# A change to a kernel

A Trainium2 kernel in Tile for eight cores. Each change is traced through the code before it is run; then its result is given, and at the end why.

## The inputs

From the reference program:

~~~python
kernel_name = 'mk_perceiver_d1_seqx_r4_138c11'
~~~

The reference program's inputs, by name, type and shape, before any split over the cores:

~~~text
x: bfloat16 [32, 64, 256]
ctx_1024: bfloat16 [32, 1601, 256]
L0_xattn_Wq: bfloat16 [256, 256]
L0_xattn_bq: bfloat16 [256]
L0_xattn_Wk: bfloat16 [256, 256]
L0_xattn_bk: bfloat16 [256]
L0_xattn_Wv: bfloat16 [256, 256]
L0_xattn_bv: bfloat16 [256]
L0_xattn_Wp: bfloat16 [256, 256]
L0_xattn_bp: bfloat16 [256]
L0_attn_attn_circuit_params: bfloat16 [16, 16]
L0_attn_ffn_circuit_params: bfloat16 [16]
L0_attn_w1: bfloat16 [1024, 16]
L0_attn_b1: bfloat16 [1024]
L0_attn_w2: bfloat16 [256, 1024]
L0_attn_b2: bfloat16 [256]
L0_attn_gamma1: bfloat16 [256]
L0_attn_beta1: bfloat16 [256]
L0_attn_gamma2: bfloat16 [256]
L0_attn_beta2: bfloat16 [256]
L0_ffn_sg: bfloat16 [704, 256]
L0_ffn_su: bfloat16 [704, 256]
L0_ffn_sd: bfloat16 [256, 704]
L0_ffn_rg: bfloat16 [7, 704, 256]
L0_ffn_ru: bfloat16 [7, 704, 256]
L0_ffn_rd: bfloat16 [7, 256, 704]
L0_ffn_wr: bfloat16 [7, 256]
L0_ffn_rb: bfloat16 [7]
~~~

## The kernel

This version passes the check below.

~~~python
import collections
import math
import ml_dtypes
import numpy as np
import concourse.bass as bass
from concourse import mybir
FP = mybir.dt.float32
BF = mybir.dt.bfloat16
HF = mybir.dt.float16
I32 = mybir.dt.int32
U32 = mybir.dt.uint32
AF = mybir.ActivationFunctionType
OP = mybir.AluOpType
AX = mybir.AxisListType
PSUM = bass.MemoryType.PSUM
NB = 4
NK = 1601
NKF = NB * NK
D = 256
E = 8
I = 704
EPS = 1e-5
MAGIC = 12582912.0
SIN_SCALE = -6.2831845
SIN_BIAS = 1.570796
INV_2PI = 1.0 / (2 * math.pi)
Z_LO = 1e-30
Z_HI = 1e30
SHARD = ("core_a", "core_b", "hbm")
def input_shard_spec():
    return {"x": (SHARD, None, None), "ctx_1024": (SHARD, None, None)}
def key_tiles():
    tiles = []
    for b in range(NB):
        for t in range(13):
            tiles.append((b, t, b * NK + t * 128, 128 if t < 12 else NK - 12 * 128))
    return tiles
def kernel(tc, ins, outs):
    nc = tc.nc
    x = ins["x"]
    ctx = ins["ctx_1024"]
    out = outs[0]
    Wq, Wk, Wv, Wp = (ins["L0_xattn_W" + c] for c in "qkvp")
    bq, bv, bp = (ins["L0_xattn_b" + c] for c in "qvp")
    eye = np.eye(128)
    mask4 = 4.0 * (np.arange(128)[:, None] // 16 == np.arange(8)[None, :])
    cb_np = eye.astype(ml_dtypes.bfloat16)
    ch_np = np.concatenate([eye, mask4], axis=1).astype(np.float16)
    cf_np = np.concatenate([eye, np.tile(np.arange(8)[None], (128, 1))], axis=1).astype(np.float32)
    ch_d = nc.inline_tensor(ch_np, name="const_hf")
    cb_d = nc.inline_tensor(cb_np, name="const_bf")
    cf_d = nc.inline_tensor(cf_np, name="const_fp")
    import contextlib
    with contextlib.ExitStack() as st:
        con = st.enter_context(tc.tile_pool(name="con", bufs=1))
        wk = st.enter_context(tc.tile_pool(name="wk", bufs=2))
        pp_s = st.enter_context(tc.tile_pool(name="pps", bufs=2, space=PSUM))
        pp_u = st.enter_context(tc.tile_pool(name="ppu", bufs=1, space=PSUM))
        pp = st.enter_context(tc.tile_pool(name="pp", bufs=3, space=PSUM))
        def PJ(dt=FP, n=512):
            return pp.tile([128, n], dt, tag="pj", name="pj")
        manual = {mybir.EngineType.PE, mybir.EngineType.Activation, mybir.EngineType.DVE, mybir.EngineType.Pool}
        st.enter_context(tc.manual_schedule(engines=manual))
        xt = con.tile([128, 2, D], BF, name="xt")
        nc.sync.dma_start(out=xt[:], in_=x[:, :, :].flatten().rearrange("(t p d) -> p t d", t=2, p=128))
        cb = con.tile([128, 128], BF, name="cb")
        nc.scalar.dma_start(out=cb[:], in_=cb_d[:, :])
        def load_sq(t, w, eng):
            eng.dma_start(out=t, in_=w[:, :].rearrange("(k p) c -> p k c", p=128))
            return t
        stage = [wk.tile([128, 1024], BF, name="PT", bufs=4)[:].rearrange("p (n k c) -> p n k c", n=2, k=2) for _ in range(2)]
        Wk_s = load_sq(stage[0][:, 0], Wk, nc.scalar)
        chc = con.tile([128, 136], HF, name="chc")
        nc.scalar.dma_start(out=chc[:], in_=ch_d[:, :])
        Wq_s = load_sq(stage[0][:, 1], Wq, nc.scalar)
        Wv_s = load_sq(stage[1][:, 0], Wv, nc.scalar)
        ident = cb[:, 0:128]
        identh = chc[:, 0:128]
        mask4c = chc[:, 128:136]
        def load_T(name, w):
            r, c = w.shape
            t = con.tile([128, c // 128, r], BF, name=name)
            nc.sync.dma_start_transpose(out=t[:], in_=w[:, :])
            return t
        bq_c = con.tile([128, 2], BF, name="bq_c")
        nc.scalar.dma_start(out=bq_c[:], in_=bq[:].rearrange("(k p) -> p k", p=128), allow_slow_non_contiguous=True)
        ctxf = ctx[:, :, :].flatten().rearrange("(n d) -> n d", d=D)
        ctxT = [wk.tile([128, 2, 1616], BF, name="ctxT", bufs=4) for b in range(NB)]
        coff = [0, 0, 0, 15]
        def load_ctx(b, lo, hi):
            r0 = b * NK - coff[b]
            nc.sync.dma_start_transpose(out=ctxT[b][:, :, lo:hi], in_=ctxf[r0 + lo : r0 + hi, :])
        load_ctx(0, 0, 400)
        load_ctx(0, 400, 1616)
        for b in range(1, NB):
            load_ctx(b, 0, 1616)
        Vp = con.tile([128, 52, 16, 17], HF, name="Vp")
        nc.vector.memset(Vp[:, :, :, 16:17], 1.0)
        halfpi = con.tile([128, 1], FP, name="halfpi")
        nc.gpsimd.memset(halfpi[:], SIN_BIAS)
        neghalf = con.tile([128, 1], FP, name="neghalf")
        nc.gpsimd.memset(neghalf[:], -0.5)
        ones_r = con.tile([1, 128], BF, name="ones_r")
        nc.gpsimd.memset(ones_r[:], 1.0)
        w2T = load_T("w2T", ins["L0_attn_w2"])
        GU = [con.tile([128, 2, 2 * I], BF, name=f"GU{e}") for e in range(6)]
        for e in range(2):
            t = wk.tile([128, 2, 1616], BF, name="ctxT", bufs=4)
            GU.append(t[:].rearrange("p k n -> p (k n)")[:, 0 : 4 * I].rearrange("p (k n) -> p k n", k=2))
        DT = con.tile([128, 6, E * D], BF, name="DT")
        rd = ins["L0_ffn_rd"][:, :, :].rearrange("e h i -> (e h) i")
        def load_down(e, f):
            nc.sync.dma_start_transpose(out=DT[:, 0:5, e * D : f * D], in_=rd[(e - 1) * D : (f - 1) * D, 0:640])
            nc.sync.dma_start_transpose(out=DT[:, 5:6, e * D : f * D], in_=rd[(e - 1) * D : (f - 1) * D, 576:704])
        for e in range(E):
            g = ins["L0_ffn_sg"][:, :] if e == 0 else ins["L0_ffn_rg"][e - 1]
            u = ins["L0_ffn_su"][:, :] if e == 0 else ins["L0_ffn_ru"][e - 1]
            nc.sync.dma_start_transpose(out=GU[e][:, :, 0:704], in_=g)
            nc.sync.dma_start_transpose(out=GU[e][:, :, 704:768], in_=u[640:704, :])
            nc.sync.dma_start_transpose(out=GU[e][:, :, 768:1408], in_=u[0:640, :])
            if e == 0:
                nc.sync.dma_start_transpose(out=DT[:, 0:5, 0:D], in_=ins["L0_ffn_sd"][:, 0:640])
                nc.sync.dma_start_transpose(out=DT[:, 5:6, 0:D], in_=ins["L0_ffn_sd"][:, 576:704])
            if e in (1, 4):
                load_down(e, 4 if e == 1 else 8)
        def transpose_to(dst, src, idn, eng, dt):
            ps = PJ(dt, 512 if dt == FP else 1024)
            k, m = src.shape
            nc.tensor.transpose(ps[:m, :k], src, idn[:k, :k])
            eng(dst, ps[:m, :k])
        vcopy = lambda o, i: nc.vector.tensor_copy(o, i)
        acopy = lambda o, i: nc.scalar.copy(o, i)
        def ln_stats(src, cycles=False):
            s6 = wk.tile([128, 6], FP, name="s6")
            nc.vector.bn_stats(out=s6[:], in_=src)
            mv = wk.tile([128, 2], FP, name="mv")
            nc.vector.bn_aggr(out=mv[:], in_=s6[:])
            ve = wk.tile([128, 1], FP, name="ve")
            nc.vector.tensor_scalar(
                out=ve[:], in0=mv[:, 1:2], scalar1=EPS, scalar2=4 * math.pi**2 if cycles else 1.0, op0=OP.add, op1=OP.mult
            )
            rs = wk.tile([128, 1], FP, name="rs")
            nc.gpsimd.tensor_tensor(out=rs[:], in0=ve[:], in1=neghalf[:], op=OP.pow)
            return mv, rs
        def normalize(dst, src, mv, rs):
            nc.vector.tensor_scalar(out=dst, in0=src, scalar1=mv[:, 0:1], scalar2=rs[:], op0=OP.subtract, op1=OP.mult)
        def square_T(name, src, eng):
            t = con.tile([128, 2, D], BF, name=name)
            ps = PJ(BF, 1024)
            for k in range(2):
                for ro in range(2):
                    nc.tensor.transpose(
                        ps[:, k * D + ro * 128 : k * D + (ro + 1) * 128], src[:, ro, k * 128 : (k + 1) * 128], ident
                    )
            eng(t[:].rearrange("p k r -> p (k r)"), ps[:, 0 : 2 * D])
            return t
        xnT = con.tile([128, 2, 256], HF, name="xnT")
        qT = con.tile([128, 2, 256], HF, name="qT")
        bq_f = con.tile([128, 2], FP, name="bq_f")
        Qbd = [con.tile([128, 2, 512], HF, name=f"Qbd{b}") for b in range(NB)]
        xs_ = [ln_stats(xt[:, tt, :]) for tt in range(2)]
        WkT = square_T("WkT", Wk_s, vcopy)
        WqT = square_T("WqT", Wq_s, acopy)
        def q_norm(tt):
            xn = wk.tile([128, D], HF, name="xn", bufs=1)
            normalize(xn[:], xt[:, tt, :], *xs_[tt])
            ps = PJ(HF, 1024)
            for k in range(2):
                nc.tensor.transpose(ps[:, k * 128 : (k + 1) * 128], xn[:, k * 128 : (k + 1) * 128], identh)
            nc.vector.tensor_copy(
                xnT[:, :, tt * 128 : (tt + 1) * 128], ps[:, 0:256].rearrange("p (k t) -> p k t", k=2)
            )
        def q_proj(tt, dc):
            ps = PJ()
            tk = slice(tt * 128, (tt + 1) * 128)
            for k in range(2):
                nc.tensor.matmul(
                    ps[:, 0:128], lhsT=WqT[:, k, dc * 128 : (dc + 1) * 128], rhs=xnT[:, k, tk],
                    start=k == 0, stop=k == 1,
                )
            if tt == 0:
                nc.vector.scalar_tensor_tensor(
                    out=Qbd[0][:, dc, :].rearrange("p (h q) -> p h q", h=8),
                    in0=ps[:, 0:64].unsqueeze(1).to_broadcast([128, 8, 64]), scalar=bq_f[:, dc : dc + 1],
                    in1=mask4c.unsqueeze(2).to_broadcast([128, 8, 64]), op0=OP.add, op1=OP.mult,
                )
            nc.vector.tensor_scalar(
                out=qT[:, dc, tk], in0=ps[:, 0:128], scalar1=bq_f[:, dc : dc + 1], scalar2=None, op0=OP.add
            )
        def q_blocks(b):
            for dc in range(2):
                nc.gpsimd.tensor_tensor(
                    out=Qbd[b][:, dc, :].rearrange("p (h q) -> p h q", h=8),
                    in0=qT[:, dc, b * 64 : (b + 1) * 64].unsqueeze(1).to_broadcast([128, 8, 64]),
                    in1=mask4c.unsqueeze(2).to_broadcast([128, 8, 64]),
                    op=OP.mult,
                )
        kT = con.tile([128, 2, 6404], HF, name="kT")
        tiles = key_tiles()
        Zall = con.tile([128, NB, 8], FP, name="Zall")
        x1 = con.tile([128, 2, D], FP, name="x1")
        OTs = {}
        Os = {}
        KC = [(0, 400), (400, 800), (800, 1200), (1200, 1601)]
        todo = collections.deque()
        for b in range(NB):
            for c in range(4):
                todo.append((b * NK + KC[c][0], 0, 4 * b + c))
        for i in range(0, 52, 2):
            todo.append((tiles[i][2], 1, i))
        todo = collections.deque(sorted(todo))
        def proj_k(j):
            b = j // 4
            lo, hi = KC[j % 4]
            o = coff[b]
            for dc in range(2):
                ps = PJ()
                for k in range(2):
                    nc.tensor.matmul(
                        ps[:, 0 : hi - lo], lhsT=WkT[:, k, dc * 128 : (dc + 1) * 128],
                        rhs=ctxT[b][:, k, o + lo : o + hi], start=k == 0, stop=k == 1,
                    )
                nc.vector.tensor_copy(kT[:, dc, b * NK + lo : b * NK + hi], ps[:, 0 : hi - lo])
        def proj_v(i):
            ps = PJ()
            for u in (i, i + 1):
                bb, _, off, m = tiles[u]
                off += coff[bb] - bb * NK
                for k in range(2):
                    nc.tensor.matmul(
                        ps[0:m, (u - i) * D : (u - i + 1) * D], lhsT=ctxT[bb][:, k, off : off + m], rhs=WvT[:, k, :],
                        start=k == 0, stop=k == 1,
                    )
            ms = [tiles[u][3] for u in (i, i + 1)]
            if ms[0] == ms[1]:
                nc.vector.tensor_copy(
                    Vp[0 : ms[0], i : i + 2, :, 0:16],
                    ps[0 : ms[0], 0 : 2 * D].rearrange("p (u h d) -> p u h d", u=2, h=16),
                )
            else:
                for u in range(2):
                    nc.vector.tensor_copy(
                        Vp[0 : ms[u], i + u, :, 0:16],
                        ps[0 : ms[u], u * D : (u + 1) * D].rearrange("p (h d) -> p h d", h=16),
                    )
        def project_until(key):
            while todo and todo[0][0] < key:
                _, kind, j = todo.popleft()
                (proj_v if kind else proj_k)(j)
        background = collections.deque()
        def advance():
            while background:
                try:
                    return next(background[0])
                except StopIteration:
                    background.popleft()
            return None
        def attention(safe, after_batch, project):
            U = None
            PT = {}
            def pv(i):
                nonlocal U
                b, t, off, m = tiles[i]
                if t == 0:
                    U = pp_u.tile([128, 512], FP, name="U")
                for hp in range(8):
                    nc.tensor.matmul(
                        U[:, hp * 34 : (hp + 1) * 34],
                        lhsT=PT[i][0:m, hp * 128 : (hp + 1) * 128],
                        rhs=Vp[0:m, i, 2 * hp : 2 * hp + 2, :].rearrange("p h d -> p (h d)"),
                        start=(t == 0 and hp == 0),
                        stop=t == 12,
                        skip_group_check=True,
                    )
                if t == 12:
                    normalise_heads(b, U)
                    after_batch(b)
            dg = None
            extra = 0
            for i in range(52):
                b, t, off, m = tiles[i]
                if safe and t == 0:
                    dg = row_max_shift(b)
                S = pp_s.tile([128, 1024], FP, name="S")
                for dc in range(2):
                    nc.tensor.matmul(
                        S[0:m, dc * 512 : (dc + 1) * 512], lhsT=kT[:, dc, off : off + m], rhs=Qbd[b][:, dc, :],
                        start=True, stop=not safe, skip_group_check=safe,
                    )
                    if safe:
                        for h4 in range(4):
                            hp = dc * 4 + h4
                            nc.tensor.matmul(
                                S[0:m, hp * 128 : (hp + 1) * 128], lhsT=ones_m[:, 0:m], rhs=dg[:, hp, :],
                                start=False, stop=True, skip_group_check=True,
                            )
                PT[i] = wk.tile([128, 1024], BF, name="PT", bufs=4)
                nc.scalar.activation(PT[i][0:m, :], S[0:m, :], AF.Exp)
                if project:
                    project_until(off + 128 * min(4, 2 + i // 4) + extra)
                if i > 0:
                    pv(i - 1)
                if advance() == "sin" and project:
                    extra += 256
                    project_until(off + 128 * 4 + extra)
            pv(51)
        proj_k(0)
        todo.popleft()
        q_norm(0)
        nc.vector.tensor_copy(bq_f[:], bq_c[:])
        q_proj(0, 0)
        q_proj(0, 1)
        WvT = square_T("WvT", Wv_s, acopy)
        q_norm(1)
        q_proj(1, 0)
        q_proj(1, 1)
        q_blocks(1)
        project_until(300)
        def row(name, v):
            t = con.tile([1, v.shape[0]], BF, name=name)
            nc.gpsimd.dma_start(out=t[:], in_=v[:].rearrange("(o n) -> o n", o=1))
            return t
        def bcast(name, v):
            t = con.tile([128, D], BF, name=name)
            nc.gpsimd.dma_start(out=t[:], in_=v[:].rearrange("(o n) -> o n", o=1).to_broadcast([128, D]))
            return t
        Wp_s = con.tile([128, 2, D], BF, name="Wp_s")
        load_sq(Wp_s[:], Wp, nc.gpsimd)
        bv_r = row("bv_r", bv)
        bp_r = row("bp_r", bp)
        w1_s = con.tile([128, 8, 16], BF, name="w1_s")
        nc.gpsimd.dma_start(out=w1_s[:], in_=ins["L0_attn_w1"][:, :].rearrange("(k p) c -> p k c", p=128))
        w1T = con.tile([17, 8, 128], BF, name="w1T")
        nc.gpsimd.dma_start(out=w1T[16:17, :, :], in_=ins["L0_attn_b1"][:].rearrange("(o k p) -> o k p", o=1, p=128))
        wr_s = con.tile([8, D], BF, name="wr_s")
        nc.gpsimd.dma_start(out=wr_s[0:7, :], in_=ins["L0_ffn_wr"][:, :])
        cf = con.tile([128, 136], FP, name="cf")
        nc.gpsimd.dma_start(out=cf[:], in_=cf_d[:, :])
        identf = cf[:, 0:128]
        iota = cf[:, 128:136]
        g1 = bcast("g1", ins["L0_attn_gamma1"])
        b1 = bcast("b1", ins["L0_attn_beta1"])
        g2 = bcast("g2", ins["L0_attn_gamma2"])
        b2 = bcast("b2", ins["L0_attn_beta2"])
        fb2_r = row("fb2_r", ins["L0_attn_b2"])
        rb_r = row("rb_r", ins["L0_ffn_rb"])
        WpT2 = con.tile([128, 2, D], BF, name="WpT2")
        Wpp = con.tile([128, 2, 2, 128], BF, name="Wpp")
        bvp = con.tile([1, 2, 128], BF, name="bvp")
        for k in range(2):
            nc.gpsimd.tensor_copy(
                Wpp[:, k].rearrange("p g (hp d) -> p g hp d", hp=8),
                Wp_s[:, k, :].rearrange("p (hp g d) -> p g hp d", hp=8, g=2),
            )
        nc.gpsimd.tensor_copy(
            bvp[:].rearrange("p g (hp d) -> p g hp d", hp=8), bv_r[:].rearrange("p (hp g d) -> p g hp d", hp=8, g=2)
        )
        wrT = con.tile([128, 2, 8], FP, name="wrT")
        br = con.tile([1, D], HF, name="br")
        def small_weights():
            for g in range(2):
                ps = PJ(BF, 1024)
                for ro in range(2):
                    nc.tensor.transpose(ps[:, ro * 128 : (ro + 1) * 128], Wpp[:, ro, g, :], ident)
                nc.vector.tensor_copy(WpT2[:, g, :], ps[:, 0:256])
                yield
            ps = PJ(BF, 1024)
            for k in range(8):
                nc.tensor.transpose(ps[0:16, k * 128 : (k + 1) * 128], w1_s[:, k, :], ident)
            yield
            nc.vector.tensor_copy(w1T[0:16].rearrange("p k f -> p (k f)"), ps[0:16, :])
            ps = PJ(BF, 1024)
            for k in range(2):
                nc.tensor.transpose(ps[:, k * 8 : k * 8 + 7], wr_s[0:7, k * 128 : (k + 1) * 128], ident[0:7, 0:7])
            nc.vector.tensor_copy(wrT[:, :, 0:7], ps[:, 0:16].rearrange("p (k e) -> p k e", k=2)[:, :, 0:7])
            ps = PJ()
            for g in range(2):
                nc.tensor.matmul(ps[:, g : g + 1], lhsT=bvp[:, g, :], rhs=ones_r[:, 0:1], start=True, stop=True)
            yield
            bv2 = con.tile([128, 2], BF, name="bv2")
            nc.vector.tensor_copy(bv2[:], ps[:, 0:2])
            yield
            ps = PJ()
            for g in range(2):
                nc.tensor.matmul(ps[0:1, 0:D], lhsT=bv2[:, g : g + 1], rhs=WpT2[:, g, :], start=g == 0, stop=g == 1)
            nc.vector.tensor_add(br[:], ps[0:1, 0:D], bp_r[:])
        def row_max_shift(b):
            dg = wk.tile([128, 8, 128], BF, name="dg", bufs=1)
            mx = wk.tile([128, 8, 4], FP, name="mx", bufs=1)
            nm = wk.tile([128, 8], BF, name="nm", bufs=1)
            for hp in range(8):
                for c in range(4):
                    a = b * NK + c * 512
                    e = min(a + 512, (b + 1) * NK)
                    ps = PJ()
                    nc.tensor.matmul(
                        ps[:, 0 : e - a], lhsT=Qbd[b][:, hp // 4, (hp % 4) * 128 : (hp % 4 + 1) * 128],
                        rhs=kT[:, hp // 4, a:e], start=True, stop=True,
                    )
                    nc.vector.reduce_max(out=mx[:, hp, c : c + 1], in_=ps[:, 0 : e - a], axis=AX.X)
            m1 = wk.tile([128, 8], FP, name="m1", bufs=1)
            nc.vector.reduce_max(out=m1[:], in_=mx[:], axis=AX.X)
            nc.vector.tensor_scalar(out=nm[:], in0=m1[:], scalar1=-1.0, scalar2=None, op0=OP.mult)
            for hp in range(8):
                nc.vector.tensor_scalar(out=dg[:, hp, :], in0=ident, scalar1=nm[:, hp : hp + 1], scalar2=None, op0=OP.mult)
            return dg
        def normalise_heads(b, U):
            Uv = U[:, 0:272].rearrange("p (hp g d) -> p hp g d", hp=8, g=2)
            O = wk.tile([128, 8, 16], HF, name="O")
            rz = wk.tile([128, 8], FP, name="rz")
            for g in range(2):
                s = slice(64 * g, 64 * g + 64)
                nc.vector.tensor_copy(Zall[s, b, :], Uv[s, :, g, 16])
            nc.vector.reciprocal(out=rz[:], in_=Zall[:, b, :])
            for g in range(2):
                s = slice(64 * g, 64 * g + 64)
                nc.vector.tensor_tensor(
                    out=O[s], in0=Uv[s, :, g, 0:16], in1=rz[s, :].unsqueeze(2).to_broadcast([64, 8, 16]), op=OP.mult
                )
            Os[b] = O
        def transpose_heads(b):
            OTs[b] = wk.tile([128, 128], HF, name="OT", bufs=3)
            transpose_to(OTs[b][:], Os[b][:].rearrange("p h d -> p (h d)"), identh, vcopy, HF)
            yield
        cpad = con.tile([128, 16, 17], FP, name="cpad")
        dpad = con.tile([128, 16, 17], FP, name="dpad")
        nc.gpsimd.memset(cpad[:, :, 0:1], 0.0)
        nc.gpsimd.memset(dpad[:], 0.0)
        nc.gpsimd.memset(dpad[:, :, 0:1], 1.0)
        g1c = con.tile([128, 16], FP, name="g1c")
        b1c = con.tile([128, 16], FP, name="b1c")
        nc.gpsimd.tensor_scalar(out=g1c[:], in0=g1[:, 0:16], scalar1=INV_2PI, scalar2=None, op0=OP.mult)
        nc.gpsimd.tensor_scalar(out=b1c[:], in0=b1[:, 0:16], scalar1=INV_2PI, scalar2=None, op0=OP.mult)
        h2T = con.tile([128, 2, 256], HF, name="h2T")
        Wt = con.tile([128, 2, 8], FP, name="Wt")
        def stt(out, in0, scalar, in1, op0, op1):
            nc.vector.scalar_tensor_tensor(out=out, in0=in0, scalar=scalar, in1=in1, op0=op0, op1=op1)
        def mid(tt):
            T = lambda name, n=D, dt=FP: wk.tile([128, n], dt, name=name, bufs=1)
            ps = PJ()
            for bb in range(2):
                b = 2 * tt + bb
                po = slice(64 * bb, 64 * bb + 64)
                nc.tensor.matmul(
                    ps[po, 0:D], lhsT=ident[:, po], rhs=xt[:, tt, :], start=True, stop=False
                )
                nc.tensor.matmul(ps[po, 0:D], lhsT=ones_r[:, 0:64], rhs=br[:], start=False, stop=False)
                for g in range(2):
                    nc.tensor.matmul(
                        ps[po, 0:D], lhsT=OTs[b][:, g * 64 : (g + 1) * 64], rhs=WpT2[:, g, :], start=False, stop=g == 1
                    )
            yield
            xx = x1[:, tt, :]
            mv, rs = ln_stats(ps[:, 0:D], cycles=True)
            yield
            h = T("h")
            normalize(h[:], ps[:, 0:D], mv, rs)
            m = T("m")
            nc.vector.tensor_scalar(out=m[:], in0=h[:], scalar1=0.25, scalar2=MAGIC, op0=OP.add, op1=OP.add)
            stt(m[:], m[:], MAGIC, h[:], OP.subtract, OP.subtract)
            nc.scalar.activation(
                cpad[:, :, 1:17], m[:].rearrange("p (g d) -> p g d", g=16), AF.Sin, bias=halfpi[:], scale=SIN_SCALE
            )
            yield
            nc.vector.tensor_copy(xx, ps[:, 0:D])
            nc.gpsimd.tensor_add(xx, xx, b2[:])
            yield "sin"
            cum = wk.tile([128, 16, 17], FP, name="cum", bufs=1)
            nc.vector.tensor_tensor_scan(
                out=cum[:].rearrange("p g d -> p (g d)"), data0=cpad[:].rearrange("p g d -> p (g d)"),
                data1=dpad[:].rearrange("p g d -> p (g d)"), initial=0.0, op0=OP.mult, op1=OP.add,
            )
            hv = h[:].rearrange("p (g d) -> p g d", g=16)
            stt(hv, hv, 2 * math.pi, cum[:, :, 1:17], OP.mult, OP.add)
            mv, rs = ln_stats(h[:])
            yield
            ya = wk.tile([128, 16], FP, name="ya")
            stt(ya[:], h[:, 0:16], mv[:, 0:1], g1c[:], OP.subtract, OP.mult)
            stt(ya[:], ya[:], rs[:], b1c[:], OP.mult, OP.add)
            wa = wk.tile([128, 16], FP, name="wa")
            nc.vector.tensor_scalar(out=wa[:], in0=ya[:], scalar1=0.25, scalar2=MAGIC, op0=OP.add, op1=OP.add)
            stt(wa[:], wa[:], MAGIC, ya[:], OP.subtract, OP.subtract)
            nc.scalar.activation(wa[:], wa[:], AF.Sin, bias=halfpi[:], scale=SIN_SCALE)
            y1 = T("y1")
            stt(y1[:], h[:], mv[:, 0:1], g1[:], OP.subtract, OP.mult)
            stt(y1[:], y1[:], rs[:], b1[:], OP.mult, OP.add)
            yield "sin"
            qf = wk.tile([128, 17], HF, name="qf")
            nc.gpsimd.memset(qf[:, 16:17], 1.0)
            nc.vector.tensor_tensor_scan(
                out=qf[:, 0:16], data0=wa[:], data1=dpad[:, 0, 1:17], initial=1.0, op0=OP.mult, op1=OP.add
            )
            yield
            qb = wk.tile([17, 128], HF, name="qb")
            transpose_to(qb[:], qf[:], identh, vcopy, HF)
            yield
            r = wk.tile([128, 8, 128], HF, name="r", bufs=1)
            phs = []
            for hf in range(2):
                phs.append(PJ())
                for k in range(4):
                    nc.tensor.matmul(
                        phs[hf][:, k * 128 : (k + 1) * 128], lhsT=w1T[:, hf * 4 + k, :], rhs=qb[:], start=True, stop=True
                    )
            rr = r[:].rearrange("p (f k) t -> p f (k t)", f=2)
            nc.vector.tensor_scalar(out=rr[:, 0], in0=phs[0][:], scalar1=0.0, scalar2=None, op0=OP.max)
            nc.scalar.activation(rr[:, 1], phs[1][:], AF.Relu)
            yield
            pf = PJ()
            nc.tensor.matmul(pf[:, 0:D], lhsT=ones_r[:], rhs=fb2_r[:], start=True, stop=False)
            for k in range(8):
                nc.tensor.matmul(pf[:, 0:D], lhsT=r[:, k, :], rhs=w2T[:, k, :], start=False, stop=k == 7)
            yield
            nc.vector.tensor_tensor(out=y1[:], in0=pf[:, 0:D], in1=y1[:], op=OP.add)
            mv, rs = ln_stats(y1[:])
            yield
            stt(y1[:], y1[:], mv[:, 0:1], g2[:], OP.subtract, OP.mult)
            stt(x1[:, tt, :], y1[:], rs[:], xx, OP.mult, OP.add)
            mv, rs = ln_stats(x1[:, tt, :])
            yield
            h2 = T("m")
            normalize(h2[:], x1[:, tt, :], mv, rs)
            yield
            pt = PJ()
            for k in range(2):
                nc.tensor.transpose(pt[:, k * 128 : (k + 1) * 128], h2[:, k * 128 : (k + 1) * 128], identf)
            pv_ = pt[:, 0:256].rearrange("p (k t) -> p k t", k=2)
            nc.vector.tensor_copy(h2T[:, :, tt * 128 : (tt + 1) * 128], pv_)
            h2Tf = wk.tile([128, 2, 128], FP, name="h2Tf", bufs=1)
            nc.vector.tensor_copy(h2Tf[:], pv_)
            yield
            pl = PJ()
            for k in range(2):
                nc.tensor.matmul(pl[:, 0:7], lhsT=h2Tf[:, k, :], rhs=wrT[:, k, 0:7], start=k == 0, stop=False)
            nc.tensor.matmul(pl[:, 0:7], lhsT=ones_r[:], rhs=rb_r[:], start=False, stop=True)
            yield
            L = wk.tile([128, 8], FP, name="L")
            nc.gpsimd.memset(L[:, 7:8], -3e38)
            nc.vector.tensor_copy(L[:, 0:7], pl[:, 0:7])
            m8 = wk.tile([128, 8], FP, name="m8")
            i8 = wk.tile([128, 8], U32, name="i8")
            nc.vector.max_with_indices(m8[:], i8[:], L[:])
            i8f = wk.tile([128, 2], FP, name="i8f")
            nc.vector.tensor_copy(i8f[:], i8[:, 0:2])
            df = wk.tile([128, 1], FP, name="df")
            nc.vector.tensor_tensor(out=df[:], in0=m8[:, 0:1], in1=m8[:, 1:2], op=OP.subtract)
            th = wk.tile([128, 1], FP, name="th")
            nc.scalar.activation(th[:], df[:], AF.Tanh, scale=0.5)
            yield
            ww = wk.tile([128, 2], FP, name="ww")
            nc.vector.tensor_scalar(out=ww[:, 0:1], in0=th[:], scalar1=0.5, scalar2=0.5, op0=OP.mult, op1=OP.add)
            nc.vector.tensor_scalar(out=ww[:, 1:2], in0=th[:], scalar1=-0.5, scalar2=0.5, op0=OP.mult, op1=OP.add)
            oh = wk.tile([128, 8], FP, name="oh")
            nc.vector.tensor_scalar(out=oh[:], in0=iota, scalar1=i8f[:, 0:1], scalar2=ww[:, 0:1], op0=OP.is_equal, op1=OP.mult)
            nc.vector.tensor_scalar(out=Wt[:, tt, :], in0=iota, scalar1=i8f[:, 1:2], scalar2=ww[:, 1:2], op0=OP.is_equal, op1=OP.mult)
            nc.vector.tensor_add(Wt[:, tt, :], Wt[:, tt, :], oh[:])
        sg = [con.tile([128, 768], BF, name=f"sg{i}") for i in range(3)]
        for t in sg:
            nc.gpsimd.memset(t[0:64, 640:768], 0.0)
        nmoe = [0]
        def moe(tt):
            acc = x1[:, tt, :]
            xs = h2T[:, :, tt * 128 : (tt + 1) * 128]
            def up(e, dst, c):
                for k in range(2):
                    nc.tensor.matmul(
                        dst, lhsT=GU[e][:, k, c * 128 : (c + 1) * 128], rhs=xs[:, k, :], start=k == 0, stop=k == 1
                    )
            def down(e, a):
                y = pp_u.tile([128, 512], FP, name="U")
                for c in range(6):
                    nc.tensor.matmul(
                        y[:, 0:D], lhsT=a[:, c, :], rhs=DT[:, c, e * D : (e + 1) * D], start=c == 0, stop=c == 5
                    )
                return y
            def combine(e, y):
                if e == 0:
                    nc.vector.tensor_tensor(out=acc, in0=y[:, 0:D], in1=acc, op=OP.add)
                else:
                    stt(acc if e < 7 else mine[:, tt, :], y[:, 0:D], Wt[:, tt, e - 1 : e], acc, OP.mult, OP.add)
            prev = y = None
            for e in range(E):
                S = pp_s.tile([128, 1024], FP, name="S")
                up(e, S[:, 768:896], 5)
                for c in range(5):
                    up(e, S[:, c * 128 : (c + 1) * 128], c)
                up(e, S[:, 640:768], 10)
                s = sg[nmoe[0] % 3]
                nmoe[0] += 1
                nc.scalar.activation(s[64:128, 640:768], S[0:64, 768:896], AF.Silu)
                nc.scalar.activation(s[:, 0:640], S[:, 0:640], AF.Silu)
                if y is not None:
                    combine(e - 2, y)
                yield
                P2 = PJ()
                for c in range(4):
                    up(e, P2[:, c * 128 : (c + 1) * 128], 6 + c)
                yield
                if prev is not None:
                    y = down(e - 1, prev)
                a = wk.tile([128, 6, 128], BF, name="a")
                av = a[:].rearrange("p k t -> p (k t)")
                nc.vector.tensor_tensor(out=av[:, 0:512], in0=P2[:], in1=s[:, 0:512], op=OP.mult)
                nc.vector.tensor_tensor(out=av[:, 512:768], in0=S[:, 640:896], in1=s[:, 512:768], op=OP.mult)
                prev = a
                yield
            combine(6, y)
            combine(7, down(7, prev))
        mine = con.tile([128, 2, D], BF, name="mine")
        every = con.tile([128, 2, 8, D], BF, name="every")
        def gather(tt):
            with tc.collective(replica_groups=[list(range(8))], shared_outs=[every[:, tt]], sems=1) as cc:
                (recv,) = cc.sems
                cc.remote_dma_broadcast_einops(every[:, tt], mine[:, tt, :], remote_sem=recv, repeat="R p f -> S p R f")
                cc.wait_inc(recv, 16, acquire=[every[:, tt]])
            ov = out[:, :, :].flatten().rearrange("(r t p d) -> t p r d", r=8, t=2, p=128)
            nc.sync.dma_start(out=ov[tt], in_=every[:, tt])
        def after(b):
            background.append(transpose_heads(b))
            if b == 0:
                background.append(small_weights())
            if b % 2 == 1:
                background.append(mid(b // 2))
        q_blocks(2)
        q_blocks(3)
        attention(False, after, True)
        filler = moe(0)
        while background:
            advance()
            next(filler, None)
        for _ in filler:
            pass
        gather(0)
        for _ in moe(1):
            pass
        gather(1)
~~~

## The check

Each version is built for the chip and then run in the instruction-level simulator with its race detector on. The run must end, and the outputs must be finite and agree with the reference within bounds. A version can fail by a data race, a semaphore race, a deadlock, NaN or inf, wrong values, a read of memory that it has not written, or a refusal by the build. The simulator fills memory that was never written with NaN and refuses most reads of bytes that still belong to an earlier tile. Tile gives a tile its slot at its first write; tiles of one tag take their slots in the order in which the code first writes them, while other ready work may be reordered; a deadlock over slots is found when the kernel is built.

## Change 1, to the kernel above

~~~diff
--- before.py
+++ after.py
@@ -54,9 +54,9 @@
     with contextlib.ExitStack() as st:
         con = st.enter_context(tc.tile_pool(name="con", bufs=1))
         wk = st.enter_context(tc.tile_pool(name="wk", bufs=2))
-        pp_s = st.enter_context(tc.tile_pool(name="pps", bufs=2, space=PSUM))
+        pp_s = st.enter_context(tc.tile_pool(name="pps", bufs=5, space=PSUM))
         pp_u = st.enter_context(tc.tile_pool(name="ppu", bufs=1, space=PSUM))
-        pp = st.enter_context(tc.tile_pool(name="pp", bufs=3, space=PSUM))
+        pp = st.enter_context(tc.tile_pool(name="pp", bufs=2, space=PSUM))
         def PJ(dt=FP, n=512):
             return pp.tile([128, n], dt, tag="pj", name="pj")
         manual = {mybir.EngineType.PE, mybir.EngineType.Activation, mybir.EngineType.DVE, mybir.EngineType.Pool}
@@ -68,12 +68,12 @@
         def load_sq(t, w, eng):
             eng.dma_start(out=t, in_=w[:, :].rearrange("(k p) c -> p k c", p=128))
             return t
-        stage = [wk.tile([128, 1024], BF, name="PT", bufs=4)[:].rearrange("p (n k c) -> p n k c", n=2, k=2) for _ in range(2)]
-        Wk_s = load_sq(stage[0][:, 0], Wk, nc.scalar)
+        def new_PT():
+            return wk.tile([128, 512], BF, name="PT", bufs=12)
+        stage = [new_PT()[:].rearrange("p (k c) -> p k c", k=2) for _ in range(3)]
+        Wk_s = load_sq(stage[0], Wk, nc.scalar)
         chc = con.tile([128, 136], HF, name="chc")
         nc.scalar.dma_start(out=chc[:], in_=ch_d[:, :])
-        Wq_s = load_sq(stage[0][:, 1], Wq, nc.scalar)
-        Wv_s = load_sq(stage[1][:, 0], Wv, nc.scalar)
         ident = cb[:, 0:128]
         identh = chc[:, 0:128]
         mask4c = chc[:, 128:136]
@@ -91,6 +91,8 @@
             r0 = b * NK - coff[b]
             nc.sync.dma_start_transpose(out=ctxT[b][:, :, lo:hi], in_=ctxf[r0 + lo : r0 + hi, :])
         load_ctx(0, 0, 400)
+        Wq_s = load_sq(stage[1], Wq, nc.sync)
+        Wv_s = load_sq(stage[2], Wv, nc.sync)
         load_ctx(0, 400, 1616)
         for b in range(1, NB):
             load_ctx(b, 0, 1616)
@@ -255,55 +257,63 @@
                 except StopIteration:
                     background.popleft()
             return None
-        def attention(safe, after_batch, project):
-            U = None
-            PT = {}
-            def pv(i):
-                nonlocal U
-                b, t, off, m = tiles[i]
-                if t == 0:
-                    U = pp_u.tile([128, 512], FP, name="U")
-                for hp in range(8):
+        def pv_tile(PTs, u, U, i):
+            b, t, off, m = tiles[i]
+            for r in range(4):
+                for dc in range(2):
+                    hp = dc * 4 + r
+                    c = (u * 2 + dc) * 128
                     nc.tensor.matmul(
                         U[:, hp * 34 : (hp + 1) * 34],
-                        lhsT=PT[i][0:m, hp * 128 : (hp + 1) * 128],
+                        lhsT=PTs[r][0:m, c : c + 128],
                         rhs=Vp[0:m, i, 2 * hp : 2 * hp + 2, :].rearrange("p h d -> p (h d)"),
-                        start=(t == 0 and hp == 0),
+                        start=(t == 0 and r == 0 and dc == 0),
                         stop=t == 12,
                         skip_group_check=True,
                     )
-                if t == 12:
-                    normalise_heads(b, U)
-                    after_batch(b)
-            dg = None
+        def attention(after_batch):
+            U = None
             extra = 0
-            for i in range(52):
-                b, t, off, m = tiles[i]
-                if safe and t == 0:
-                    dg = row_max_shift(b)
-                S = pp_s.tile([128, 1024], FP, name="S")
-                for dc in range(2):
-                    nc.tensor.matmul(
-                        S[0:m, dc * 512 : (dc + 1) * 512], lhsT=kT[:, dc, off : off + m], rhs=Qbd[b][:, dc, :],
-                        start=True, stop=not safe, skip_group_check=safe,
-                    )
-                    if safe:
-                        for h4 in range(4):
-                            hp = dc * 4 + h4
+            queue = collections.deque()
+            def pv_all():
+                nonlocal U
+                while queue:
+                    i, u, PTs = queue.popleft()
+                    b, t = tiles[i][0:2]
+                    if t == 0:
+                        U = pp_u.tile([128, 512], FP, name="U")
+                    pv_tile(PTs, u, U, i)
+                    if t == 12:
+                        normalise_heads(b, U)
+                        after_batch(b)
+                        break
+            for n in range(26):
+                S = [pp_s.tile([128, 512], FP, name="S") for _ in range(4)]
+                for u in range(2):
+                    b, t, off, m = tiles[2 * n + u]
+                    for dc in range(2):
+                        c = (u * 2 + dc) * 128
+                        for r in range(4):
+                            rows = slice(32 * r, 32 * r + 32)
                             nc.tensor.matmul(
-                                S[0:m, hp * 128 : (hp + 1) * 128], lhsT=ones_m[:, 0:m], rhs=dg[:, hp, :],
-                                start=False, stop=True, skip_group_check=True,
+                                S[r][0:m, c : c + 128], lhsT=kT[rows, dc, off : off + m],
+                                rhs=Qbd[b][rows, dc, r * 128 : (r + 1) * 128], start=True, stop=True,
                             )
-                PT[i] = wk.tile([128, 1024], BF, name="PT", bufs=4)
-                nc.scalar.activation(PT[i][0:m, :], S[0:m, :], AF.Exp)
-                if project:
-                    project_until(off + 128 * min(4, 2 + i // 4) + extra)
-                if i > 0:
-                    pv(i - 1)
-                if advance() == "sin" and project:
-                    extra += 256
-                    project_until(off + 128 * 4 + extra)
-            pv(51)
+                PTs = [new_PT() for _ in range(4)]
+                for r in range(4):
+                    nc.scalar.activation(PTs[r][:], S[r][:], AF.Exp)
+                pv_all()
+                queue.append((2 * n, 0, PTs))
+                queue.append((2 * n + 1, 1, PTs))
+                key = off + m
+                project_until(key + min(384, 256 + 32 * n) + extra)
+                for _ in range(3):
+                    if advance() == "sin":
+                        extra += 256
+                        project_until(key + 384 + extra)
+                        break
+            while queue:
+                pv_all()
         proj_k(0)
         todo.popleft()
         q_norm(0)
@@ -451,10 +461,15 @@
                     )
             yield
             xx = x1[:, tt, :]
-            mv, rs = ln_stats(ps[:, 0:D], cycles=True)
+            if tt == 0:
+                nc.vector.tensor_copy(xx, ps[:, 0:D])
+                src = xx
+            else:
+                src = ps[:, 0:D]
+            mv, rs = ln_stats(src, cycles=True)
             yield
             h = T("h")
-            normalize(h[:], ps[:, 0:D], mv, rs)
+            normalize(h[:], src, mv, rs)
             m = T("m")
             nc.vector.tensor_scalar(out=m[:], in0=h[:], scalar1=0.25, scalar2=MAGIC, op0=OP.add, op1=OP.add)
             stt(m[:], m[:], MAGIC, h[:], OP.subtract, OP.subtract)
@@ -462,7 +477,8 @@
                 cpad[:, :, 1:17], m[:].rearrange("p (g d) -> p g d", g=16), AF.Sin, bias=halfpi[:], scale=SIN_SCALE
             )
             yield
-            nc.vector.tensor_copy(xx, ps[:, 0:D])
+            if tt == 1:
+                nc.vector.tensor_copy(xx, src)
             nc.gpsimd.tensor_add(xx, xx, b2[:])
             yield "sin"
             cum = wk.tile([128, 16, 17], FP, name="cum", bufs=1)
@@ -554,7 +570,7 @@
             nc.vector.tensor_scalar(out=oh[:], in0=iota, scalar1=i8f[:, 0:1], scalar2=ww[:, 0:1], op0=OP.is_equal, op1=OP.mult)
             nc.vector.tensor_scalar(out=Wt[:, tt, :], in0=iota, scalar1=i8f[:, 1:2], scalar2=ww[:, 1:2], op0=OP.is_equal, op1=OP.mult)
             nc.vector.tensor_add(Wt[:, tt, :], Wt[:, tt, :], oh[:])
-        sg = [con.tile([128, 768], BF, name=f"sg{i}") for i in range(3)]
+        sg = [con.tile([128, 768], BF, name=f"sg{i}") for i in range(2)]
         for t in sg:
             nc.gpsimd.memset(t[0:64, 640:768], 0.0)
         nmoe = [0]
@@ -580,19 +596,21 @@
                     stt(acc if e < 7 else mine[:, tt, :], y[:, 0:D], Wt[:, tt, e - 1 : e], acc, OP.mult, OP.add)
             prev = y = None
             for e in range(E):
-                S = pp_s.tile([128, 1024], FP, name="S")
-                up(e, S[:, 768:896], 5)
-                for c in range(5):
-                    up(e, S[:, c * 128 : (c + 1) * 128], c)
-                up(e, S[:, 640:768], 10)
-                s = sg[nmoe[0] % 3]
+                A, B = [pp_s.tile([128, 512], FP, name="S") for _ in range(2)]
+                up(e, B[:, 256:384], 5)
+                up(e, B[:, 0:128], 4)
+                up(e, B[:, 128:256], 10)
+                for c in range(4):
+                    up(e, A[:, c * 128 : (c + 1) * 128], c)
+                s = sg[nmoe[0] % 2]
                 nmoe[0] += 1
-                nc.scalar.activation(s[64:128, 640:768], S[0:64, 768:896], AF.Silu)
-                nc.scalar.activation(s[:, 0:640], S[:, 0:640], AF.Silu)
+                nc.scalar.activation(s[64:128, 640:768], B[0:64, 256:384], AF.Silu)
+                nc.scalar.activation(s[:, 512:640], B[:, 0:128], AF.Silu)
+                nc.scalar.activation(s[:, 0:512], A[:], AF.Silu)
                 if y is not None:
                     combine(e - 2, y)
                 yield
-                P2 = PJ()
+                P2 = pp_s.tile([128, 512], FP, name="S")
                 for c in range(4):
                     up(e, P2[:, c * 128 : (c + 1) * 128], 6 + c)
                 yield
@@ -601,7 +619,7 @@
                 a = wk.tile([128, 6, 128], BF, name="a")
                 av = a[:].rearrange("p k t -> p (k t)")
                 nc.vector.tensor_tensor(out=av[:, 0:512], in0=P2[:], in1=s[:, 0:512], op=OP.mult)
-                nc.vector.tensor_tensor(out=av[:, 512:768], in0=S[:, 640:896], in1=s[:, 512:768], op=OP.mult)
+                nc.vector.tensor_tensor(out=av[:, 512:768], in0=B[:, 128:384], in1=s[:, 512:768], op=OP.mult)
                 prev = a
                 yield
             combine(6, y)
@@ -623,7 +641,7 @@
                 background.append(mid(b // 2))
         q_blocks(2)
         q_blocks(3)
-        attention(False, after, True)
+        attention(after)
         filler = moe(0)
         while background:
             advance()
~~~

### Trace

1. Hunks in order.
- Pools: `pps` goes 2 to 5 bufs (tiles become one bank), `pp` 3 to 2; `ppu` stays 1.
- Staging: tag `PT` becomes [128, 512] BF with 12 slots; `stage` holds three of them; Wq and Wv load from `nc.sync`.
- Attention: rewritten over 26 pairs of key tiles, four one-bank `S` tiles per pair, 32-row matmuls, a full-tile Exp, a queue for PV, and a new projection schedule.
- `mid`: for tt == 0 the sum is copied to `xx` early.
- `sg`: 3 to 2 buffers.
- `moe`: `S` is split into `A`, `B`, and `P2` moves to tag `S`.
- The call becomes `attention(after)`.

2. PSUM space. Old: 2 tiles of 4096 bytes are 4 banks, plus 1, plus 3, giving 8. New: 5 + 1 + 2 = 8 banks. It fits exactly.

3. SBUF space. PT goes from 4 × 2048 = 8192 to 12 × 1024 = 12288 bytes. `sg` drops 1536. Adding up `con` gives about 160486: Vp 28288, GU 33792, DT 24576, kT 25616, Qbd 8192, `every` 8192, w2T 4096, sg 3072, the rest small. `wk` gives about 51524: PT 12288, ctxT 25856, `a` 3072, `r` 2048, the rest small. Rounding each tile to 32 bytes adds about 614. The total is about 212624, against about 208 KiB. This is tight, but on these figures it fits.

4. Are the new stage loads sound? `load_sq(stage[1], Wq, nc.sync)` writes a [128, 2, 256] view, 512 elements, as `stage[r]` now is. `WqT` and `WvT` read them after the load; Tile tracks these. It closes.

5. PT slots. Stages take 3; n = 0 and n = 1 take 8; n = 2 takes the last and three stage slots, whose readers (`square_T`) are earlier in PE order. Normally pair n-1 is consumed by `pv_all()` in trip n. At n = 7 the queue holds tiles 12 and 13; tile 12 has t = 12, so `break` leaves 13. At n = 8, PTs of 6, 7 and 8 are live: 12 slots. Exp of n = 8 needs slots of n = 5, consumed at n = 6. No cycle.

6. Row tiling legality. `kT[rows, dc, ...]` and `Qbd[b][rows, ...]` both start at 32r. Head pair r within dc has only rows 32r to 32r+31 nonzero under `mask4c`, so K = 32 loses nothing. Could different row tiles collide in one PSUM bank? The Trainium skill's PSUM page says different row tiles cannot access one bank at the same time; here each r has its own `S[r]`, a bank of its own. That hazard is avoided.

7. Values of PV. PT column `c = (u * 2 + dc) * 128` in `PTs[r]` matches the write into `S[r]`. U's only `start` is at t = 0, r = 0, dc = 0, the first issue into that bank; the later column ranges have their bits cleared and overwrite. Correct.

8. Projection ahead of use. Before the loop `project_until(300)` does V pair 0, and `proj_k(0)` covers keys 0–399. At n = 0, key = 256, limit 512: K chunk 400 and V at 256 are done; n = 1 needs keys to 512. At n = 1 the limit is 512 + 288 = 800, and n = 2 needs 768. At n = 5 the limit is 1536 + 384 = 1920; n = 6 needs 1729, including chunk 1601. Every read is written first.

9. PJ with two slots. `small_weights` and `mid` hold one `ps` over a yield while projections cycle through the other slot; slots come from a free pool. `phs` takes two inside one step with none held. For tt == 0 the early copy into `xx` releases `ps` sooner; for tt == 1 projections are over and P2 no longer uses PJ. No cycle appears.

10. The full-tile Exp. The old line was `nc.scalar.activation(PT[i][0:m, :], S[0:m, :], AF.Exp)`; the new one is `nc.scalar.activation(PTs[r][:], S[r][:], AF.Exp)`. Is every element of `S[r]` written? For n = 0 both tiles have m = 128; columns 0–511 on 128 partitions are all written. At n = 6 the tiles are 12 and 13. Tile 12 has m = 1601 - 1536 = 65, so the matmuls write `S[r][0:65, 0:256]`; tile 13 writes `S[r][0:128, 256:512]`. Partitions 65–127 of columns 0–255 receive nothing from this tile.

11. Could some other write cover that region? The matmul output names partitions 0–64 only; on the remaining inactive partitions of a written quadrant the Trainium skill's PSUM page says data is untouched. No memset of `S` exists in the printed code. By n = 6, 24 earlier S tiles have used the five slots, so those bytes were last written by an earlier S tile. The numbers would be finite, and `pv_tile` reads only `PTs[r][0:m, ...]`, so the output would be unaffected. The read itself is nevertheless of bytes still belonging to an earlier tile, which the simulator refuses. The same happens at n = 12 (columns 256–511), 19 and 25.

12. Remaining places. `moe`: B's columns 0–383 are all written before `B[:, 128:384]` and the Silu reads; A and P2 are full. Three S tiles per expert against five slots: the next P2 takes a slot freed by A's Silu or by earlier DVE products. With two `sg`, the buffer for e is rewritten at e + 2, after the products of e; Tile orders this. The zero rows 0–63 of columns 640–767 stay untouched. `tensor_tensor` with one PSUM input each is legal.

13. Weighing. Space is tight but appears to fit, and slots, row tiles and values hold. The certain fault is the Exp at n = 6 over `S[r][65:128, 0:256]`, which the tile never wrote, on every schedule. It does not alter results, so only a lenient check would let it by. The forecast is a refused read of stale PSUM.

Verdict before the run: it reads memory that it has not written, or goes out of bounds (chance of passing: 14 in 100).

### Result

The version read memory that it had not written, or went out of bounds.

~~~text
concourse.bass_interp.WorkerFailure: Worker process crashed during simulation: 1 (exit code 1), 2 (exit code 1), 3 (exit code 1), 4 (exit code 1), 5 (exit code 1), 6 (exit code 1), 7 (exit code 1), 8 (exit code 1)
Worker 1 raised RuntimeError: Attempt to read data for psum tensor S_656 (id: 53) accessed memory that's potentially conflicting with
- S_550 (line 291, id: 44)
(The other workers' errors are in this exception's `raised`, and on stderr.)
~~~

## Trying a fix

Steps 10 and 11 found this fault. `S_656` is the tile that the full Exp reads, likely one of trip n = 6; `S_550`, from line 291, is the earlier holder of the bytes. Each key tile's Exp must stop at its own m, as the matmuls do.

~~~diff
--- before.py
+++ after.py
@@ -302,5 +302,11 @@
                 PTs = [new_PT() for _ in range(4)]
                 for r in range(4):
-                    nc.scalar.activation(PTs[r][:], S[r][:], AF.Exp)
+                    ms = [tiles[2 * n + u][3] for u in range(2)]
+                    if ms[0] == ms[1]:
+                        nc.scalar.activation(PTs[r][0 : ms[0], :], S[r][0 : ms[0], :], AF.Exp)
+                    else:
+                        for u in range(2):
+                            cs = slice(u * 256, (u + 1) * 256)
+                            nc.scalar.activation(PTs[r][0 : ms[u], cs], S[r][0 : ms[u], cs], AF.Exp)
                 pv_all()
                 queue.append((2 * n, 0, PTs))
~~~

In trips 6, 12, 19 and 25 the Exp now splits into two column halves of 256, each limited to 65 or 128 partitions. Every byte read was written by that tile's matmuls, and `pv_tile` reads only `0:m` of the result. No tile or slot is added; 16 more Exp instructions appear. The build already passed space and slots. What remains is a fault in the later phases, `mid` or `moe`, that the crash hid; their reads look fully written. Chance of passing: 88 in 100.

The patched version passed the check.

The pass confirms that the reads are now legal, the values agree and no further fault was hidden; the patched version was not run on a chip. The patch cures the fault and gives up the single full-tile Exp in four trips. "Each key tile's Exp must stop at its own m" is too strong: writing the remaining rows of `S[r]` before the Exp would also mend it. That `S_656` belongs to n = 6 stays a guess.

## Why change 1 failed

The rule that decides the case comes from the stated check: most reads of bytes that still belong to an earlier tile are refused, this Exp's among them, whether or not the values read are used later. The earlier kernel was protected by `S[0:m, :]`, which kept the Exp within the rows that the matmuls of the same tile had written.

By the code, the stale read could not change the output on a chip: `pv_tile` takes `PTs[r][0:m, c : c + 128]`, so the stale rows' exponentials are dropped. No chip run was made.

The trace in hindsight. The forecast was right. Step 10 decided it, with the arithmetic of m = 65, and step 11 excluded any other writer. Step 8 has an omission and step 3 a slip. Step 8 says `project_until(300)` "does V pair 0"; the entry at key 256 is also below 300, so tiles 2 and 3 are projected there too, which leaves its conclusion intact. In step 3 the rounding to 32 bytes comes to 630 by the code, not 614, so the total is 212640, still under about 212,800. The 12 live PT slots at n = 8 and the tails at n = 12, 19 and 25 recount. The first result already settled that the version builds, so the space and slot questions of steps 3, 5 and 9 did not stop it. The patched version then ran to the end with values within bounds, which bears out the conclusions of steps 6 (for the values), 7, 8 and 12.

To carry over. When a per-tile activation sliced to `[0:m]` is widened to the whole PSUM tile so that two key tiles share it, check the short last tile of each batch: every partition and column read must be written by that same tile.
